# A change to a kernel

A Trainium2 kernel in Tile for eight cores. Each change is traced through the code before it is run; then its result is given, and at the end why.

## The inputs

From the reference program:

~~~python
kernel_name = 'mk_prb_d2_jaxref_r8_179cee'
~~~

The reference program's inputs, by name, type and shape, before any split over the cores:

~~~text
L0_attn_x: bfloat16 [4, 1024, 128]
L0_attn_w_kv_down: bfloat16 [128, 128]
L0_attn_w_kv_up: bfloat16 [128, 2048]
L0_attn_w_q: bfloat16 [128, 1024]
L0_attn_w_out: bfloat16 [1024, 128]
L0_ffn_w_gate: bfloat16 [352, 128]
L0_ffn_w_up: bfloat16 [352, 128]
L0_ffn_w_down: bfloat16 [128, 352]
L1_attn_wq: bfloat16 [128, 128]
L1_attn_bq: bfloat16 [128]
L1_attn_wk: bfloat16 [128, 128]
L1_attn_bk: bfloat16 [128]
L1_attn_wv: bfloat16 [128, 128]
L1_attn_bv: bfloat16 [128]
L1_attn_wo: bfloat16 [128, 128]
L1_attn_bo: bfloat16 [128]
L1_attn_rel_bias: bfloat16 [32, 16]
L1_ffn_W1: bfloat16 [512, 128]
L1_ffn_b1: bfloat16 [512]
L1_ffn_W2: bfloat16 [128, 512]
L1_ffn_b2: bfloat16 [128]
~~~

## The kernel

This version passes the check below. Parts that the changes do not touch are left out, as marked.

~~~python
import numpy as np
from concourse import bass, mybir
from concourse.libnrt import (
    PhysicalAddress,
    get_dma_mask_from_physical,
    logical_to_physical_core_id,
    TRN2_NUM_CORES_PER_NODE as NODE,
)
AF = mybir.ActivationFunctionType
ALU = mybir.AluOpType
AX = mybir.AxisListType
F32, F16, BF, U32, I32 = (mybir.dt.float32, mybir.dt.float16, mybir.dt.bfloat16, mybir.dt.uint32, mybir.dt.int32)
GROUPS = [list(range(8))]
NEG = -1.0e30
S8 = float(np.sqrt(8.0))
EXPMASK = 0x7F800000
SHIFT = 25.0
RC_HI, RC_LO = 1e27, 1e-35
def input_shard_spec():
    b = ("core_a", "core_b")
    return {
        "L0_attn_x": (b, None, None),
        "L0_attn_w_q": (None, "hbm"),
        "L0_attn_w_out": ("hbm", None),
        "L0_ffn_w_gate": ("hbm", None),
        "L0_ffn_w_up": ("hbm", None),
        "L0_ffn_w_down": (None, "hbm"),
    }
def _phys(arm, rank):
    base = arm.logical - arm.logical % 8
    return logical_to_physical_core_id((base + rank) % NODE, arm.node_id_4, trn_type="TRN2")
def _route(arm, dst_rank):
    pd = _phys(arm, dst_rank)
    return dict(
        dma_engine_mask=get_dma_mask_from_physical(arm.pa.phys % NODE, pd),
        pid=PhysicalAddress.from_phys(pd).pnc,
        routing_id=arm.pa.rid,
    )
def _n_engines(arm, src, dst):
    return bin(get_dma_mask_from_physical(_phys(arm, src), _phys(arm, dst))).count("1")
def _buckets():
    r = np.arange(-127, 257)
    n = r
    nf = np.maximum(n, 1).astype(np.float32)
    large = 16 + (np.log(nf / np.float32(16)) / np.float32(np.log(8.0)) * np.float32(16)).astype(np.int32)
    large = np.minimum(large, 31)
    return np.maximum(np.where(n < 16, n, large), 0)
def kernel(tc, ins, outs):
    nc = tc.nc
    out = outs[0]
    mm = nc.tensor.matmul
    V, A, G = nc.vector, nc.scalar, nc.gpsimd
    import ml_dtypes
    eye = np.eye(128)
    kk, qq = np.meshgrid(np.arange(128), np.arange(128), indexing="ij")
    mT = np.where(kk > qq, NEG, 0.0)
    c_f32 = nc.inline_tensor(eye.astype(np.float32), name="c_eye32")
    c_f16 = nc.inline_tensor(eye.astype(np.float16), name="c_eye16")
    fl = eye[::-1]
    c_flip = nc.inline_tensor(np.concatenate([fl, np.roll(fl, 64, 0)], 1).astype(np.float16), name="c_flip")
    c_bf = nc.inline_tensor(np.concatenate([eye, mT, mT.T, np.roll(eye, 64, 0), np.roll(mT, 64, 0)], 1).astype(ml_dtypes.bfloat16), name="c_bf")
    sel = np.zeros((128, 8, 128))
    for p in range(2):
        for h in range(8):
            sel[64 * p + h, h, :] = 1.0
    c_sel = nc.inline_tensor(sel.astype(np.float16), name="c_sel")
    bk = _buckets()
    oh = (np.arange(32)[:, None] == bk[None, :]).astype(np.float32)
    oh[31, :] -= 1.0
    c_oh = nc.inline_tensor(oh.astype(ml_dtypes.bfloat16), name="c_oh")
    qL = np.zeros((5, 4, 4, 32))
    kL = np.zeros((5, 4, 4, 32))
    kL[0, :, :, 8] = 1.0
    for r in range(4):
        qL[1 + r, :, :, 9 + r] = S8
    qR = np.zeros((2, 5, 512))
    kR = np.zeros((5, 1024))
    qR[:, 0] = 1.0
    kR[0] = 1.0
    for r in range(3):
        qR[:, 1 + r, : 128 * (r + 1)] = 1.0
        kR[1 + r, 128 * (r + 1) : 128 * (r + 2)] = 1.0
    qR[0, 4] = 1.0
    kR[4, 512:] = 1.0
    c_qL = nc.inline_tensor(qL.reshape(5, 512).astype(np.float16), name="c_qL")
    c_kL = nc.inline_tensor(kL.reshape(5, 512).astype(np.float16), name="c_kL")
    c_qR = nc.inline_tensor(qR.reshape(10, 512).astype(np.float16), name="c_qR")
    c_kR = nc.inline_tensor(kR.astype(np.float16), name="c_kR")
    vm = np.zeros((128, 2), np.float32)
    for v in range(2):
        vm[(np.arange(128) // 32) % 2 == v, v] = 1.0 / S8
    c_vm = nc.inline_tensor(vm, name="c_vm")
    hf = np.zeros((2, 128, 1), np.float32)
    hf[1] = 1.0
    c_hf = nc.inline_tensor(hf.reshape(256, 1), name="c_hf")
    from contextlib import ExitStack
    with ExitStack() as es:
        cp = es.enter_context(tc.sbuf_pool(name="cp", bufs=1))
        wk2 = es.enter_context(tc.sbuf_pool(name="wk2", bufs=2))
        dr = es.enter_context(tc.tile_pool(name="dr", bufs=1, space=bass.MemoryType.DRAM))
        def T(shape, dt, name, tag=None):
            return cp.tile(shape, dt, name=name, tag=tag or name)
        wt = T([128, 512], BF, "wt")
        G.memset(wt[:], 0.0)
        epst = T([128, 1], F32, "epst")
        G.memset(epst[:], 1e-5)
        mhalf = T([128, 4], F32, "mhalf")
        G.memset(mhalf[:], -0.5)
        xb = T([128, 8, 128], BF, "xb")
        xsrc = ins["L0_attn_x"][:, :, :].rearrange("b (t p) c -> p (b t) c", p=128)
        nc.sync.dma_start(out=xb[:, 0, :], in_=xsrc[:, 0, :])
        id16 = T([128, 128], F16, "id16")
        nc.scalar.dma_start(out=id16[:], in_=c_f16[:, :])
        nc.sync.dma_start(out=xb[:, 1:4, :], in_=xsrc[:, 1:4, :])
        wkvd = T([128, 128], BF, "wkvd")
        nc.scalar.dma_start(out=wkvd[:], in_=ins["L0_attn_w_kv_down"][:, :])
        wq0 = T([128, 512], BF, "wq0")
        nc.scalar.dma_start(out=wq0[:], in_=ins["L0_attn_w_q"][:, :])
        pid_s = nc.sync.partition_id()
        h_s = pid_s % 2
        wkv = T([128, 2, 512], BF, "wkv")
        wsrc = ins["L0_attn_w_kv_up"]
        nc.sync.dma_start(out=wkv[:, 0, :], in_=wsrc[:, bass.ds(h_s * 512, 512)])
        cbf = T([128, 5, 128], BF, "cbf")
        nc.sync.dma_start(out=cbf[:], in_=c_bf[:, :].rearrange("p (a b) -> p a b", a=5))
        idbf, mskT, mskN = cbf[:, 0, :], cbf[:, 1, :], cbf[:, 2, :]
        nc.sync.dma_start(out=xb[:, 4:8, :], in_=xsrc[:, 4:8, :])
        pid_g = nc.gpsimd.partition_id()
        h_g = pid_g % 2
        id32 = T([128, 128], F32, "id32")
        nc.sync.dma_start(out=id32[:], in_=c_f32[:, :])
        nc.sync.dma_start(out=wkv[:, 1, :], in_=wsrc[:, bass.ds(h_s * 512 + 1024, 512)])
        csel = T([128, 8, 128], F16, "csel")
        nc.sync.dma_start(out=csel[:], in_=c_sel[:, :, :])
        wgu = T([88, 4, 128], BF, "wgu")
        nc.sync.dma_start(out=wgu[:, 0:2, :], in_=ins["L0_ffn_w_gate"][:, :].rearrange("(a p) c -> p a c", p=88))
        nc.sync.dma_start(out=wgu[:, 2:4, :], in_=ins["L0_ffn_w_up"][:, :].rearrange("(a p) c -> p a c", p=88))
        wdn = T([128, 176], BF, "wdn")
        nc.sync.dma_start(out=wdn[:], in_=ins["L0_ffn_w_down"][:, :])
        wo0 = T([128, 4, 128], BF, "wo0")
        nc.sync.dma_start(out=wo0[:], in_=ins["L0_attn_w_out"][:, :].rearrange("(c p) n -> p c n", p=128))
        wl1raw = {}
        for nm in ("wq", "wk", "wv", "wo"):
            wl1raw[nm] = T([128, 128], BF, "l1" + nm)
            nc.sync.dma_start(out=wl1raw[nm][:], in_=ins["L1_attn_" + nm][:, :])
        rb = T([32, 16], BF, "rb")
        nc.sync.dma_start(out=rb[:], in_=ins["L1_attn_rel_bias"][:, :])
        coh = T([32, 384], BF, "coh")
        nc.sync.dma_start(out=coh[:], in_=c_oh[:, :])
# ... lines 150 to 159 left out
        bqk = T([1, 2, 128], BF, "bqk")
        nc.sync.dma_start(out=bqk[:, 0, :], in_=ins["L1_attn_bq"][:].unsqueeze(0))
        nc.sync.dma_start(out=bqk[:, 1, :], in_=ins["L1_attn_bk"][:].unsqueeze(0))
        wt1 = T([128, 4, 128], BF, "w1w")
        nc.sync.dma_start(out=wt1[:], in_=ins["L1_ffn_W1"][:, :].rearrange("(c p) n -> p c n", p=128))
        wt2 = T([128, 4, 128], BF, "w2w")
        nc.sync.dma_start(out=wt2[:], in_=ins["L1_ffn_W2"][:, :].rearrange("p (c n) -> p c n", c=4))
        b1 = T([128, 4], BF, "b1")
        bvc = T([128, 1], BF, "bvc")
        bob2 = T([1, 2, 128], BF, "bob2")
        with nc.allow_non_contiguous_dma(reason="bias columns"):
            nc.sync.dma_start(out=b1[:], in_=ins["L1_ffn_b1"][:].rearrange("(c p) -> p c", p=128))
            nc.sync.dma_start(out=bvc[:], in_=ins["L1_attn_bv"][:].unsqueeze(1))
        nc.sync.dma_start(out=bob2[:, 0, :], in_=ins["L1_attn_bo"][:].unsqueeze(0))
        nc.sync.dma_start(out=bob2[:, 1, :], in_=ins["L1_ffn_b2"][:].unsqueeze(0))
        rx = T([128, 8, 128], F16, "rx")
        gat = T([128, 8, 4, 128], BF, "gat")
# ... lines 177 to 188 left out
        def l1_zeros():
            for t in (twq, twk, qLt, kLt, qRt, kRt, *mpad):
                G.memset(t[:], 0.0)
            nc.sync.dma_start(out=qLt[0:5].rearrange("r a b c -> r (a b c)"), in_=c_qL[:, :])
            nc.sync.dma_start(out=kLt[0:5].rearrange("r a b c -> r (a b c)"), in_=c_kL[:, :])
            nc.sync.dma_start(out=qRt[0:5], in_=c_qR[bass.ds(h_s * 5, 5), :])
            nc.sync.dma_start(out=kRt[0:5], in_=c_kR[:, :])
        def l1_ones():
            G.memset(v1[:], 0.0)
            G.memset(v1[:, :, :, 8:9], 1.0)
        def ln_mv(src, n, nm):
            st = T([128, n, 6], F32, nm + "st")
            mv = T([128, n, 2], F32, nm + "mv")
            for t in range(n):
                V.bn_stats(out=st[:, t, :], in_=src(t))
                V.bn_aggr(out=mv[:, t, :], in_=st[:, t, :])
            return mv
        def ln_eps(mv, n, nm):
            v = T([128, n], F32, nm + "v")
            V.tensor_scalar(out=v[:], in0=mv[:, :, 1], scalar1=1e-5, scalar2=None, op0=ALU.add)
            return v
        def ln_rs(mv, n, nm):
            r = T([128, n], F32, nm + "r")
            G.tensor_tensor(out=r[:], in0=ln_eps(mv, n, nm)[:], in1=mhalf[:, 0:n], op=ALU.pow)
            return r
        def quant(x3, P, nb, out3, nm):
            bc = lambda ap: ap.unsqueeze(2).to_broadcast([P, nb, 16])
            sc = T([P, nb], F32, nm + "sc")
            y = wk2.tile([P, nb, 16], F32, tag="qy", name=nm + "y")
            def scale():
                am = T([P, nb], F32, nm + "am")
                V.tensor_reduce(out=am[:], in_=x3, axis=AX.X, op=ALU.max, apply_absolute_value=True)
                V.tensor_scalar(out=sc[:], in0=am[:], scalar1=float(np.float32(1.0 / 6.0)), scalar2=1e-12, op0=ALU.mult, op1=ALU.max)
                rc = T([P, nb], F32, nm + "rc")
                V.tensor_scalar(out=rc[:], in0=sc[:], scalar1=1.0 + 2.0**-22, scalar2=None, op0=ALU.mult)
                V.reciprocal(rc[:], rc[:])
                G.tensor_tensor(out=y[:], in0=x3, in1=bc(rc[:]), op=ALU.mult)
            def round_():
                K = wk2.tile([P, nb, 16], F32, tag="qK", name=nm + "K")
                V.tensor_scalar(out=K[:].bitcast(U32), in0=y[:].bitcast(U32), scalar1=EXPMASK, scalar2=None, op0=ALU.bitwise_and)
                V.tensor_scalar(out=K[:], in0=K[:], scalar1=1.0, scalar2=1.5 * 2.0**22, op0=ALU.max, op1=ALU.mult)
                V.tensor_tensor(out=y[:], in0=y[:], in1=K[:], op=ALU.add)
                V.tensor_tensor(out=y[:], in0=y[:], in1=K[:], op=ALU.subtract)
                G.tensor_tensor(out=out3, in0=y[:], in1=bc(sc[:]), op=ALU.mult)
            return scale, round_
        blk = lambda i: slice(128 * i, 128 * i + 128)
        def warm(o):
            n = o.shape[-1]
            mm(o, wt[:, 0:128], wt[:, 0:n], start=True, stop=True)
        with tc.collective(replica_groups=GROUPS, shared_outs=[rx[:], gat[:]], sems=6) as cc:
            l0 = ExitStack()
            order = lambda: tc.manual_schedule(engines={mybir.EngineType.PE, mybir.EngineType.DVE, mybir.EngineType.Activation})
            ps0 = l0.enter_context(tc.psum_pool(name="ps0", bufs=2))
            pp0 = l0.enter_context(tc.sbuf_pool(name="pp0", bufs=5))
            def big(name):
                return ps0.tile([128, 1024], F32, tag="st", bufs=3, name=name)
            def small(name, dt=F32, tag="m"):
                return ps0.tile([128, 512 if dt == F32 else 1024], dt, tag=tag, bufs=1, name=name)
# ... lines 247 to 249 left out
            latT = T([128, 1024], F16, "latT")
            qT = T([128, 4, 1024], F16, "qT", "qT")
            kT = T([128, 4, 1024], F16, "kT", "kT")
            oT = T([128, 8, 512], F16, "oT")
            tx = T([128, 8, 128], F16, "tx")
# ... lines 255 to 258 left out
            def norm0(ts, mv, r):
                for i, t in enumerate(ts):
                    last = V.tensor_scalar(out=xn16[:, t, :], in0=xb[:, t, :], scalar1=mv[:, i, 0:1], scalar2=r[:, i : i + 1], op0=ALU.subtract, op1=ALU.mult)
                return last
            def norm32(ts, mv, r):
                for i, t in enumerate(ts):
                    G.tensor_scalar(out=xn[:, t, :], in0=xb[:, t, :], scalar1=mv[:, i, 0:1], scalar2=r[:, i : i + 1], op0=ALU.subtract, op1=ALU.mult)
            def copy(eng, out, in_):
                (V.tensor_copy if eng is V else A.copy)(out=out, in_=in_)
            def front_t(t0, n):
                pt = small("pxT", F16)
                for i in range(n):
                    nc.tensor.transpose(pt[:, blk(i)], xn16[:, t0 + i, :], id16[:])
                A.copy(out=xnT[:, toks(t0, n)], in_=pt[:, 0 : 128 * n])
            def front_l(t0, n, eng, pre=0):
                p = small("plat", tag="m" if n == 4 else "po")
                for _ in range(pre):
                    warm(p[:, 0:512])
                mm(p[:, 0 : 128 * n], wkvd[:], xnT[:, toks(t0, n)], start=True, stop=True)
                copy(eng, latT[:, toks(t0, n)], p[:, 0 : 128 * n])
            def front_qk(dst, wsb, src, t0, n, c0, eng, scale=None):
                w = 128 if n == 1 else 512
                m = 512 // w if n == 1 else 2
                p = big("pqk")
                for d in range(m):
                    mm(p[:, w * d : w * d + 128 * n], wsb[:, blk(c0 + d)], src[:, toks(t0, n)], start=True, stop=True)
                o, i = dst[:, c0 : c0 + m, toks(t0, n)], p[:, 0 : w * m].rearrange("p (c n) -> p c n", c=m)[:, :, 0 : 128 * n]
                if scale:
                    A.mul(o, i, scale)
                else:
                    copy(eng, o, i)
            front_q = lambda t0, n, c0: front_qk(qT, wq0, xnT, t0, n, c0, A, 0.125)
            front_k = lambda t0, n, c0, eng: front_qk(kT, wkv[:, 0], latT, t0, n, c0, eng)
            def front_v(t, eng):
                p = big("pv")
                for d in range(2):
                    mm(p[:, half(d)], latT[:, blk(t + d)], wkv[:, 1, :], start=True, stop=True)
                copy(eng, v0[:, t : t + 2, :, 0:64], p[:].rearrange("p (t h d) -> p t h d", t=2, h=8))
            def rows(par):
                return slice(64 * par, 64 * par + 64)
            def normalise(j, po, par, hs):
                V.reciprocal(rcs[:, j, 4 * par : 4 * par + 4], po[:, :, 64])
                V.tensor_tensor(out=o16s[j][:].rearrange("p a b d -> p (a b) d")[:, hs, :], in0=po[:, :, 0:64], in1=rcs[:, j, 4 * par : 4 * par + 4].unsqueeze(2).to_broadcast([128, 4, 64]), op=ALU.mult)
            o16s = {}
            def true_banks(j, par):
                hs = [2 * c + par for c in range(4)]
                off = [(h, i) for h in hs for i in range(j)]
                return [[(h, j) for h in hs]] + [off[4 * b : 4 * b + 4] for b in range(len(off) // 4)]
            def true_max(j):
                mp = wk2.tile([128, 8, 8], F32, tag="mp", name="mp")
                for b in range(j + 1):
                    for par in range(2):
                        bl = true_banks(j, par)[b]
                        tl = big("s")
                        if b == 0:
                            mm(tl[:, 0:512], idbf, mskN.unsqueeze(1).to_broadcast([128, 4, 128]), start=True, stop=False)
                        for n, (h, i) in enumerate(bl):
                            mm(tl[:, blk(n)], qT[rows(par), h // 2, blk(j)], kT[rows(par), h // 2, blk(i)], start=(b > 0 and n == 0), stop=(n == 3))
                        t3 = tl[:, 0:512].rearrange("p (n k) -> p n k", n=4)
                        if b == 0:
                            V.tensor_reduce(out=mp[:, par::2, j], in_=t3, axis=AX.X, op=ALU.max)
                        else:
                            for n, (h, i) in enumerate(bl):
                                V.tensor_reduce(out=mp[:, h, i : i + 1], in_=tl[:, blk(n)], axis=AX.X, op=ALU.max)
                mg = mneg[j % 2]
                V.tensor_reduce(out=mg[:, 0:8], in_=mp[:, :, 0 : j + 1], axis=AX.X, op=ALU.max, negate=True)
                V.tensor_copy(mg[:, 64:72], mg[:, 0:8])
                return mg
            def true_scores(j, mt, par):
                pus = {}
                for b in range(j + 1):
                    bl = true_banks(j, par)[b]
                    tl = big("st")
                    if b == 0:
                        mm(tl[:, 0:512], idbf, mskT.unsqueeze(1).to_broadcast([128, 4, 128]), start=True, stop=False)
                    for n, (h, i) in enumerate(bl):
                        mm(tl[:, blk(n)], kT[rows(par), h // 2, blk(i)], qT[rows(par), h // 2, blk(j)], start=(b > 0 and n == 0), stop=False)
                    for n, (h, i) in enumerate(bl):
                        mm(tl[:, blk(n)], csel[rows(par), h, :], mt[rows(par), :], start=False, stop=(n == 3))
                    pu = wk2.tile([128, 512], BF, tag="put", name="put")
                    A.activation(pu[:], tl[:, 0:512], AF.Exp)
                    for n in range(4):
                        pus[bl[n]] = pu[:, blk(n)]
                return pus
            def true_values(j, par, pus, tag):
                if par == 0:
                    o16s[j] = wk2.tile([128, 2, 4, 64], F16, tag="o16", name="o16")
                po = small("po", tag=tag)
                po3 = po[:, 0:260].rearrange("p (h d) -> p h d", h=4)
                for c in range(4):
                    h = 2 * c + par
                    for i in range(j + 1):
                        mm(po3[:, c, :], pus[(h, i)], v0[:, i, h, :], start=(i == 0), stop=(i == j))
                normalise(j, po3, par, slice(par, 8, 2))
            def transpose_o(j, cs=range(4), tag="m"):
                p = small("poT", F16, tag=tag)
                for c in cs:
                    nc.tensor.transpose(p[:, blk(c)], o16s[j][:, c // 2, 2 * (c % 2) : 2 * (c % 2) + 2, :].rearrange("p a b -> p (a b)") , id16[:])
                sl = slice(128 * cs[0], 128 * cs[-1] + 128)
                V.tensor_copy(oT[:, j, sl], p[:, sl])
            mbig = T([128, 15, 128], BF, "mbig")
            def mask_table():
                G.memset(mbig[:, 0:7, :], 0.0)
                G.tensor_copy(mbig[:, 7, :], mskN)
                G.memset(mbig[:, 8:15, :], NEG)
            def true_pair(j, c):
                qf = wk2.tile([128, 128], F16, tag="qf", bufs=1, name="qf")
                V.tensor_copy(qf[:], qT[:, bass.ds(c, 1), bass.ds(128 * j, 128)].rearrange("p a b -> p (a b)"))
                kf = pp0.tile([128, 1024], F16, tag="pu", name="kf")
                V.tensor_copy(kf[:], kT[:, bass.ds(c, 1), :].rearrange("p a b -> p (a b)"))
                po = small("pof", tag="po")
                po3 = po[:, 0:130].rearrange("p (h d) -> p h d", h=2)
                for par in range(2):
                    tl = big("stf")
                    for b in range(2):
                        mm(tl[:, half(b)], idbf, mbig[:, bass.ds(7 - j + 4 * b, 4), :].rearrange("p a b -> p (a b)"), start=True, stop=False)
                        mm(tl[:, half(b)], qf[rows(par), :], kf[rows(par), half(b)], start=False, stop=True)
                    nm = wk2.tile([128, 1], F32, tag="nmf", name="nmf")
                    V.tensor_reduce(out=nm[:], in_=tl[:], axis=AX.X, op=ALU.max, negate=True)
                    pu = pp0.tile([128, 1024], BF, tag="pu", name="puf")
                    A.activation(pu[:], tl[:], AF.Exp, bias=nm[:, 0:1])
                    pt = small("ptf", BF)
                    for i in range(8):
                        nc.tensor.transpose(pt[:, blk(i)], pu[:, blk(i)], idbf)
                    puT = pp0.tile([128, 1024], BF, tag="pu", name="putf")
                    V.tensor_copy(puT[:], pt[:])
                    for i in range(8):
                        mm(po3[:, par, :], puT[:, blk(i)], v0[:, i, bass.ds(2 * c + par, 1), :].rearrange("p a b -> p (a b)"), start=(i == 0), stop=(i == 7))
                rcf = wk2.tile([128, 2], F32, tag="rcf", name="rcf")
                V.reciprocal(rcf[:], po3[:, :, 64])
                of = wk2.tile([128, 2, 64], F16, tag="of", name="of")
                V.tensor_tensor(out=of[:], in0=po3[:, :, 0:64], in1=rcf[:].unsqueeze(2).to_broadcast([128, 2, 64]), op=ALU.mult)
                p = small("poTf", F16)
                nc.tensor.transpose(p[:, 0:128], of[:].rearrange("p a b -> p (a b)"), id16[:])
                V.tensor_copy(oT[:, bass.ds(j, 1), bass.ds(128 * c, 128)].rearrange("p a b -> p (a b)"), p[:, 0:128])
            def true_finish(j):
                pf = small("pff")
                for c in range(4):
                    mm(pf[:, 0:128], oT[:, bass.ds(j, 1), blk(c)].rearrange("p a b -> p (a b)"), wo0[:, c, :], start=(c == 0), stop=False)
                for a in range(2):
                    mm(pf[:, 0:128], hqT[:, a, bass.ds(128 * j, 128)], wdT[:, a, :], start=False, stop=(a == 1))
                V.tensor_copy(tx[:, bass.ds(j, 1), :].rearrange("p a b -> p (a b)"), pf[:, 0:128])
            pend = []
            pos = {}
            def unit(j, c):
                w = 128 * (j + 1)
                if j < 4:
                    t = big("st")
                    tl = [t[:, 512 * par : 512 * par + 512] for par in range(2)]
                else:
                    tl = [big("st")[:] for _ in range(2)]
                if j < 5:
                    warm(tl[0][:, 0:512])
                for i in range(j + 1):
                    for par in range(2):
                        mm(tl[par][:, blk(i)], kT[rows(par), c, blk(i)], qT[rows(par), c, blk(j)], start=(i % 4 == 0), stop=(i % 4 == 3 and i < j))
                for x in range(2):
                    for par in range(2):
                        mm(tl[par][:, blk(j)], cbf[rows(par), 3 * x, :], cbf[rows(par), 3 * x + 1, :], start=False, stop=(x == 1))
                pu = pp0.tile([128, 2, w], BF, tag="pu", name="pu")
                for par in range(2):
                    h = 2 * c + par
                    A.activation(pu[:, par, :], tl[par][:, 0:w], AF.Exp, bias=nb[:, h : h + 1])
                pend.append((j, c, pu))
            def drain(n=0):
                while len(pend) > n:
                    j, c, pu = pend.pop(0)
                    if c == 0:
                        o16s[j] = wk2.tile([128, 2, 4, 64], F16, tag="o16", name="o16")
                    if c % 2 == 0:
                        pos[j] = small("po", tag="po")
                    po3 = pos[j][:, 0:260].rearrange("p (h d) -> p h d", h=4)
                    for par in range(2):
                        h = 2 * c + par
                        for i in range(j + 1):
                            mm(po3[:, 2 * (c % 2) + par, :], pu[:, par, blk(i)], v0[:, i, h, :], start=(i == 0), stop=(i == j))
                    if c % 2:
                        a = c // 2
                        normalise(j, po3, a, slice(4 * a, 4 * a + 4))
                    if c == 3:
                        late.append(j)
            late = []
            def attend(*todo):
                for j, c, *work in todo:
                    unit(j, c)
                    drain(1)
                    for w in work:
                        w()
                    if late and late[0] < j and c:
                        transpose_o(late.pop(0))
            def residual(sl):
                n = sl.stop - sl.start
                o = bass.ds(h_g * 4 + sl.start, n) if sl.start < 4 else bass.ds(sl.start - h_g * 4, n)
                G.tensor_tensor(out=xs[:, o, :], in0=xb[:, sl, :], in1=tx[:, sl, :], op=ALU.add)
            def finish_mm(pf, j, cs, ffn, first, last):
                todo = [(hqT[:, a, blk(j)], wdT[:, a, :]) for a in range(2) if ffn] + [(oT[:, j, blk(c)], wo0[:, c, :]) for c in cs]
                for n, (l, r) in enumerate(todo):
                    mm(pf, l, r, start=(first and n == 0), stop=(last and n == len(todo) - 1))
            def finish_out(pf, js):
                sl = slice(js[0], js[-1] + 1)
                V.tensor_copy(tx[:, sl, :], pf[:, 0 : 128 * len(js)].rearrange("p (a b) -> p a b", b=128))
                if js[-1] < 7:
                    residual(sl)
            def finish0(*js):
                pf = small("pf")
                for n, j in enumerate(js):
                    finish_mm(pf[:, blk(n)], j, range(4), True, True, True)
                finish_out(pf, js)
            wguq = T([88, 4, 128], F32, "wguq")
            wguT = T([128, 352], F32, "wguT")
            wdq = T([128, 176], F16, "wdq")
            wdT = T([88, 2, 128], F16, "wdT")
            q_wgu = quant(wgu[:].rearrange("p a (n s) -> p (a n) s", s=16), 88, 32, wguq[:].rearrange("p a (n s) -> p (a n) s", s=16), "qwg")
            q_wdn = quant(wdn[:].rearrange("p (n s) -> p n s", s=16), 128, 11, wdq[:].rearrange("p (n s) -> p n s", s=16), "qwd")
            def ffn_wgt():
                p = small("pwg")
                for a in range(4):
                    nc.tensor.transpose(p[:, 88 * a : 88 * a + 88], wguq[:, a, :], id32[0:88, 0:88])
                V.tensor_copy(wguT[:], p[:, 0:352])
            def ffn_wdt():
                p = small("pwd", F16)
                for a in range(2):
                    nc.tensor.transpose(p[0:88, blk(a)], wdq[:, 88 * a : 88 * a + 88], id16[:])
                V.tensor_copy(wdT[:], p[0:88, 0:256].rearrange("p (a b) -> p a b", a=2))
            hqT = T([88, 2, 1024], F16, "hqT")
            fx = {}
            def ffn_x(n):
                xq = fx["xq", n] = wk2.tile([128, 4, 128], F32, tag="xq", bufs=1, name="xq")
                fx["qx", n] = quant(xn[:, 4 * n : 4 * n + 4, :].rearrange("p a (n s) -> p (a n) s", s=16), 128, 32, xq[:].rearrange("p a (n s) -> p (a n) s", s=16), f"qx{n}")
                fx["qx", n][0]()
            def ffn_xt(n):
                xqT = fx["xqT", n] = wk2.tile([128, 512], F32, tag="xqT", bufs=1, name="xqT")
                p = small("pxq")
                for t in range(4):
                    nc.tensor.transpose(p[:, blk(t)], fx["xq", n][:, t, :], id32[:])
                V.tensor_copy(xqT[:], p[:])
                fx["hid", n] = wk2.tile([128, 4, 176], F32, tag="hid", bufs=1, name="hid")
            def ffn_gu(n, t):
                xqT, hid = fx["xqT", n], fx["hid", n]
                p = big("pgu")
                p3 = p[:].rearrange("p (t n) -> p t n", t=2)
                for d in range(2):
                    mm(p3[:, d, 0:352], xqT[:, blk(t + d)], wguT[:], start=True, stop=True)
                th = wk2.tile([128, 2, 176], F32, tag="th", name="th")
                A.activation(th[:], p3[:, :, 0:176], AF.Tanh, scale=0.5)
                sg = wk2.tile([128, 2, 176], F32, tag="sg", name="sg")
                V.scalar_tensor_tensor(out=sg[:], in0=th[:], scalar=1.0, in1=p3[:, :, 0:176], op0=ALU.add, op1=ALU.mult)
                V.scalar_tensor_tensor(out=hid[:, t : t + 2, :], in0=sg[:], scalar=0.5, in1=p3[:, :, 176:352], op0=ALU.mult, op1=ALU.mult)
            def ffn_h(n):
                hq = fx["hq", n] = wk2.tile([128, 4, 176], F16, tag="hq", bufs=1, name="hq")
                fx["qh", n] = quant(fx["hid", n][:].rearrange("p a (n s) -> p (a n) s", s=16), 128, 44, hq[:].rearrange("p a (n s) -> p (a n) s", s=16), f"qh{n}")
                fx["qh", n][0]()
            def ffn_ht(n):
                p = small("phq", F16)
                for a in range(2):
                    for t in range(4):
                        nc.tensor.transpose(p[0:88, blk(4 * a + t)], fx["hq", n][:, t, 88 * a : 88 * a + 88], id16[:])
                V.tensor_copy(hqT[:, :, 512 * n : 512 * n + 512], p[0:88, :].rearrange("p (a n) -> p a n", a=2))
            wl1 = {}
            def l1_weights():
                p = small("pwl", BF)
                for n, nm in enumerate(("wq", "wk", "wv", "wo")):
                    nc.tensor.transpose(p[:, blk(n)], wl1raw[nm][:], idbf)
                p4 = lambda n: p[:, blk(n)].rearrange("p (g i d) -> p g i d", g=4, i=4)
                V.tensor_copy(twq[:, :, :, 0:8], p4(0))
                V.tensor_copy(twk[:, :, :, 0:8], p4(1))
                tvo = T([128, 2, 128], BF, "tvo")
                V.tensor_copy(tvo[:].rearrange("p a b -> p (a b)"), p[:, 256:512])
                wl1["wv"], wl1["wo"] = tvo[:, 0, :], tvo[:, 1, :]
            tab = T([128, 2, 16, 2, 128], F16, "tab")
            tabx = T([128, 2, 16, 128], F16, "tabx")
            def l1_tables():
                p = small("pvec")
                mm(p[0:16, 0:384], rb[:], coh[:], start=True, stop=True)
                vec = T([16, 384], F16, "vec")
                V.tensor_copy(vec[:], p[0:16, 0:384])
                vd = dr.tile([16, 384], F16, name="vd")
                nc.sync.dma_start(out=vd[:], in_=vec[:])
                with nc.allow_non_contiguous_dma(reason="Toeplitz"):
                    for b_, x0 in ((0, 0), (1, 128)):
                        src = bass.AP(tensor=vd[:].tensor, offset=vd[:].offset + x0, ap=[[1, 128], [384, 16], [1, 128]])
# ... lines 540 to 549 left out
            def l1_subdiag():
                for a in range(2):
                    V.tensor_scalar(out=tabx[:, a], in0=tab[:, a, :, 1, :], scalar1=hfl[:, 0:1], scalar2=None, op0=ALU.mult)
            def ternary(w, nm):
                a = T([128, 4, 128], BF, nm + "a")
                s1 = T([128, 1], F32, nm + "s1")
                def asum():
                    V.tensor_reduce(out=s1[:], in_=w[:].rearrange("p a b -> p (a b)"), axis=AX.X, op=ALU.add, apply_absolute_value=True)
                def codes():
                    p = small("pt" + nm)
                    mm(p[:, 0:1], ones32[:], s1[:], start=True, stop=True)
                    th = T([128, 2], F32, nm + "th")
                    V.tensor_scalar(out=th[:, 0:1], in0=p[:, 0:1], scalar1=1.0 / 65536.0, scalar2=1e-8, op0=ALU.mult, op1=ALU.max)
                    V.tensor_scalar(out=th[:, 0:1], in0=th[:, 0:1], scalar1=0.5, scalar2=None, op0=ALU.mult)
                    V.tensor_scalar(out=th[:, 1:2], in0=th[:, 0:1], scalar1=-1.0, scalar2=None, op0=ALU.mult)
                    V.tensor_scalar(out=a[:], in0=w[:], scalar1=th[:, 0:1], scalar2=None, op0=ALU.is_gt)
                    V.scalar_tensor_tensor(out=a[:], in0=w[:], scalar=th[:, 1:2], in1=a[:], op0=ALU.is_lt, op1=ALU.subtract)
                def turn():
                    p = alloc[0]("pu" + nm, BF)
                    for c in range(4):
                        nc.tensor.transpose(p[:, blk(c)], a[:, c, :], idbf)
                    wts[nm] = T([128, 4, 128], BF, nm + "t")
                    V.tensor_scalar(out=wts[nm][:].rearrange("p a b -> p (a b)"), in0=p[:, 0:512], scalar1=-1.0, scalar2=None, op0=ALU.mult)
                return asum, codes, turn
            alloc = [small]
            tern1, tern2 = ternary(wt1, "w1"), ternary(wt2, "w2")
            wts = {}
            b1f = T([128, 4], F32, "b1f")
            G.tensor_copy(b1f[:], b1[:])
            def l1_consts():
                p = alloc[0]("pcr")
                mm(p[0:1, 0:128], bvc[:], wl1["wo"], start=True, stop=True)
                crow = wts["crow"] = T([1, 128], F32, "crow")
                V.tensor_tensor(out=crow[:], in0=p[0:1, 0:128], in1=bob2[:, 0, :], op=ALU.add)
                V.tensor_tensor(out=crow[:], in0=crow[:], in1=bob2[:, 1, :], op=ALU.add)
            nb = T([128, 8], F32, "nb")
            run = lambda f, *a: (lambda: f(*a))
            def first_tile():
                pus = [true_scores(0, mt0, par) for par in range(2)]
                true_values(0, 0, pus[0], "po")
                true_values(0, 1, pus[1], "m")
                late.append(0)
            with tc.manual_schedule(engines={mybir.EngineType.PE, mybir.EngineType.Activation, mybir.EngineType.DVE, mybir.EngineType.Pool}):
                w = big("warm")
                expt = T([128, 1], F32, "expt")
                A.activation(expt[:], epst[:], AF.Exp)
# ... lines 596 to 599 left out
                norm0([0], mvA, rA)
                front_t(0, 1)
                front_l(0, 1, A)
                mvB = ln_mv(lambda t: xb[:, 1 + t, :], 3, "lnB")
# ... lines 604 to 606 left out
                norm0([1, 2, 3], mvB, rB)
                mg0 = true_max(0)
                front_t(1, 3)
                front_l(1, 3, A, 2)
                front_q(1, 3, 0)
                front_k(1, 3, 0, A)
                p = small("pm", F16)
                nc.tensor.transpose(p[:, 0:128], mg0[:], id16[:])
                cmin = T([8, 1], F32, "cmin")
                V.tensor_reduce(out=cmin[:], in_=p[0:8, 0:128], axis=AX.X, op=ALU.min)
                dg = T([8, 8], F32, "dg")
                V.tensor_scalar(out=dg[:], in0=id32[0:8, 0:8], scalar1=cmin[:, 0:1], scalar2=None, op0=ALU.mult)
                mt0 = wk2.tile([128, 128], F16, tag="mt", name="mt")
                V.tensor_copy(mt0[:], p[:, 0:128])
                p = small("pcb")
                mm(p[:, 0:8], ones32[0:8, :], dg[:], start=True, stop=True)
                V.tensor_scalar(out=nb[:], in0=p[:, 0:8], scalar1=SHIFT, scalar2=None, op0=ALU.add)
                mvC = ln_mv(lambda t: xb[:, 4 + t, :], 4, "lnC")
                rC = ln_rs(mvC, 4, "lnC")
                front_v(0, V)
                last = norm0([4, 5, 6, 7], mvC, rC)
                norm32([0], mvA, rA)
                norm32([1, 2, 3], mvB, rB)
                norm32([4, 5, 6, 7], mvC, rC)
            with tc.issue_after(last.ins), tc.manual_schedule(engines={mybir.EngineType.PE, mybir.EngineType.Activation, mybir.EngineType.Pool}):
                attend(
                    (1, 0, run(front_q, 1, 3, 2)),
                    (1, 1, run(front_k, 1, 3, 2, V)),
                    (1, 2, first_tile, run(front_v, 2, A)),
                    (1, 3, run(front_t, 4, 4), q_wgu[0]),
                    (2, 0, run(front_l, 4, 4, A), q_wgu[1]),
                    (2, 1, run(front_q, 4, 4, 0), run(front_k, 4, 4, 0, V)),
                    (2, 2, run(front_q, 4, 4, 2), q_wdn[0], l1_zeros),
                    (2, 3, run(front_k, 4, 4, 2, V)),
                    (3, 0, run(front_v, 4, A), ffn_wgt),
                    (3, 1, run(ffn_x, 0)),
                    (3, 2, run(front_v, 6, V), q_wdn[1]),
                    (3, 3, l1_tables, lambda: fx["qx", 0][1]()),
                    (4, 0, l1_weights, run(ffn_x, 1)),
                    (4, 1, mask_table),
                    (4, 2, run(ffn_xt, 0), lambda: fx["qx", 1][1]()),
                    (4, 3, run(ffn_gu, 0, 0)),
                    (5, 0, run(ffn_gu, 0, 2), tern1[0]),
                    (5, 1, run(ffn_h, 0), l1_ones),
                    (5, 2, run(ffn_xt, 1), l1_subdiag),
                    (5, 3, run(ffn_gu, 1, 0), ffn_wdt),
                    (6, 0, run(ffn_gu, 1, 2), tern1[1]),
                    (6, 1, lambda: fx["qh", 0][1]()),
                    (6, 2, run(ffn_h, 1), tern1[2]),
                    (6, 3, run(ffn_ht, 0), tern2[0]),
                    (7, 0, run(finish0, 0, 1, 2, 3), lambda: fx["qh", 1][1]()),
                    (7, 1),
                    (7, 2, tern2[1]),
                    (7, 3, run(ffn_ht, 1), run(transpose_o, 7, (0, 1))),
                )
                drain()
                ext = T([128, 2], F32, "ext")
                V.tensor_reduce(out=ext[:, 0:1], in_=rcs[:].rearrange("p a b -> p (a b)"), axis=AX.X, op=ALU.max)
                V.tensor_reduce(out=ext[:, 1:2], in_=rcs[:].rearrange("p a b -> p (a b)"), axis=AX.X, op=ALU.min)
                pf = small("pf")
                for n, j in enumerate((4, 5, 6)):
                    finish_mm(pf[:, blk(n)], j, range(4), True, True, True)
                pf7 = big("pf7")
                finish_mm(pf7[:, 0:128], 7, (0, 1), True, True, False)
                transpose_o(7, (2, 3), "po")
                bad = T([128, 1], F32, "bad")
                V.tensor_scalar(out=bad[:], in0=ext[:, 0:1], scalar1=RC_HI, scalar2=None, op0=ALU.is_gt)
                V.scalar_tensor_tensor(out=bad[:], in0=ext[:, 1:2], scalar=RC_LO, in1=bad[:], op0=ALU.is_lt, op1=ALU.add)
                finish_out(pf, (4, 5, 6))
                p = big("pbad")
                mm(p[0:1, 0:1], bad[:], ones32[:, 0:1], start=True, stop=True)
                nbad = T([1, 1], I32, "nbad")
                V.tensor_copy(nbad[:], p[0:1, 0:1])
                finish_mm(pf7[:, 0:128], 7, (2, 3), False, False, True)
                finish_out(pf7, (7,))
            w1t = wts["w1"]
            rv = nc.values_load(nbad[0:1, 0:1], min_val=0, max_val=256)
            with tc.If(rv > 0):
                with tc.For_i(1, 8, 1) as j:
                    with tc.For_i(0, 4, 1) as c:
                        true_pair(j, c)
                    true_finish(j)
                residual(slice(0, 4))
                residual(slice(4, 7))
            for arm in tc.SwitchCoreId([mybir.EngineType.Pool], n=4 * NODE):
                d = 4 * ((arm.logical % 8) ^ 1) % 8
                for n in range(2):
# ... lines 694 to 701 left out
            def big1(name="d", dt=F32):
                return ps1.tile([128, 1024 if dt == F32 else 2048], dt, tag="d", bufs=3, name=name)
            def misc(name, dt=F32):
                return ps1.tile([128, 512 if dt == F32 else 1024], dt, tag="m", bufs=1, name=name)
            x1 = T([128, 8, 128], F32, "x1", "x32")
            xm16 = T([128, 8, 128], F16, "xm16", "x16")
            xmT = T([128, 1024], F16, "xmT", "xT")
            q1 = T([128, 2, 4, 512], F16, "q1", "qT")
            k1 = T([128, 4, 1024], F16, "k1", "kT")
            g1 = T([128, 4, 512], BF, "g1")
            qaug = {}
            def ln1(n):
# ... lines 714 to 717 left out
                else:
# ... lines 719 to 722 left out
                    A.activation(expt1[:], sd[:, 0:1], AF.Gelu)
                for i, t in enumerate(ts):
                    last = V.tensor_scalar(out=xm16[:, t, :], in0=x1[:, t, :], scalar1=mv[:, i, 0:1], scalar2=r[:, i : i + 1], op0=ALU.subtract, op1=ALU.mult)
                return last
            def turn1(n):
                pt = misc("pxmT", F16)
                for i in range(4):
                    nc.tensor.transpose(pt[:, blk(i)], xm16[:, 4 * n + i, :], id16[:])
                for i in range(2):
                    A.copy(out=xmT[:, 512 * n + 256 * i : 512 * n + 256 * i + 256], in_=pt[:, 256 * i : 256 * i + 256])
            def const_q(g, p):
                mm(p[:, 0:512], qLt[:, g].rearrange("p a b -> p (a b)"), qRt[:], start=True, stop=False)
            def const_k(g, n, p):
                s = slice(512 * n, 512 * n + 512)
                mm(p[:, 0:512], kLt[:, g].rearrange("p a b -> p (a b)"), kRt[:, s], start=True, stop=False)
            def proj_q(g, where=None, ready=False):
                p = where or misc("pq1")
                if not ready:
                    const_q(g, p)
                mm(p[:, 0:512], twq[:, g].rearrange("p a b -> p (a b)"), xmT[:, 0:512], start=False, stop=True)
                split = [lambda v=v: A.activation(q1[:, v, g, :], p[:, 0:512], AF.Copy, scale=vmask[:, v : v + 1]) for v in range(2)]
                split[0]()
                if ready:
                    return split[1]
                split[1]()
            def proj_k(g, n, where=None, ready=False):
                p = where or misc("pk1")
                s = slice(512 * n, 512 * n + 512)
                if not ready:
                    const_k(g, n, p)
                mm(p[:, 0:512], twk[:, g].rearrange("p a b -> p (a b)"), xmT[:, s], start=False, stop=True)
                A.copy(out=k1[:, g, s], in_=p[:, 0:512])
            def ffn1(c):
                p = big1("ph1")
                for d in range(2):
                    mm(p[:, 512 * d : 512 * d + 512], w1t[:, c + d, :], xmT[:, 0:512], start=True, stop=True)
                for d in range(2):
                    A.activation(g1[:, c + d, :], p[:, 512 * d : 512 * d + 512], AF.Gelu, bias=b1f[:, c + d : c + d + 1])
            def values1():
                p = big1("pv1")
                for t in range(8):
                    mm(p[:, blk(t)], xmT[:, blk(t)], wl1["wv"], start=(t % 4 == 0), stop=(t % 4 == 3))
                A.copy(out=v1[:, :, :, 0:8], in_=p[:].rearrange("p (t h d) -> p t h d", t=8, h=16))
            def rw(i):
                return slice(32 * i, 32 * i + 32)
            def rw2(u):
                return slice(64 * u, 64 * u + 64)
            def sub(t, r, x, h):
                return tab[r, x, h, 1, :] if t else tabx[r, x, h, :]
# ... lines 772 to 775 left out
            def maxes(d, pre=0):
# ... lines 777 to 779 left out
                if (v, n, tt) == (0, 0, 0):
                    mps[s_] = wk2.tile([128, 2, 4, 2], F32, tag="mp1", name="mp1")
                tl = big1()
                bd = {t: "d", (t - 1) % 8: "s"}
                hit = [k for k in bd if k // 4 == n]
                def scores():
                    for _ in range(pre):
                        warm(tl[:, 0:512])
                    for u in range(2):
                        mm(tl[:, 512 * u : 512 * u + 512], q1[rw2(u), v, g, blk(t)], k1[rw2(u), g, 512 * n : 512 * n + 512], start=True, stop=(not hit))
                def band():
                    for m, k in enumerate(hit):
                        for x in range(2):
                            for u in range(2):
                                h = 4 * g + 2 * u + v
                                r = rw2(u)
                                tb = tab[r, x, h, 0, :] if bd[k] == "d" else sub(t, r, x, h)
                                c = 64 * (x == u)
                                o = 512 * u + 128 * (k % 4) + c
                                mm(tl[:, o : o + 64], tb, flip[r, x, c : c + 64], start=False, stop=(x == 1 and m == len(hit) - 1))
                    V.tensor_reduce(out=mps[s_][:, tt, v::2, n], in_=tl[:].rearrange("p (u k) -> p u k", u=2), axis=AX.X, op=ALU.max)
                return scores, band
            def augment_max(s_, v):
                V.tensor_reduce(out=mpad[s_ % 2][:, v, :, v::2, 8], in_=mps[s_][:, :, v::2, :], axis=AX.X, op=ALU.max, negate=True)
            def augment(s_, v):
                tp, g = steps[s_]
                p = misc("pma")
                mm(p[:, 0:256], id16[:], q1[:, v, g, 256 * tp : 256 * tp + 256], start=True, stop=False)
                for tt in range(2):
                    mm(p[:, blk(tt)], mpad[s_ % 2][:, v, tt].rearrange("p a b -> p (a b)"), id16[:], start=False, stop=(tt == 1))
                qa = qaug[s_, v] = wk2.tile([128, 256], F16, tag="qa", bufs=4, name="qa")
                A.copy(out=qa[:], in_=p[:, 0:256])
            def exps(a):
# ... lines 813 to 815 left out
                qa = qaug[s_, v]
                tl = big1()
                todo = []
                for e in range(2):
# ... lines 820 to 826 left out
                def scores():
                    for e in range(2):
                        k = 2 * kk + e
                        for u in range(2):
                            mm(tl[:, 512 * u + 256 * e : 512 * u + 256 * e + 256], k1[rw2(u), g, blk(k)], qa[rw2(u), :], start=(e == 0), stop=(e == 1 and not todo))
                def band():
                    for n, (a0, a1, f) in enumerate(todo):
                        for x in range(2):
                            for u in range(2):
                                r = rw2(u)
                                mm(tl[:, 512 * u + a0 : 512 * u + a1], flip[r, x, :], f(r, x, 4 * g + 2 * u + v), start=False, stop=(x == 1 and n == len(todo) - 1))
                    pu = pp1.tile([128, 1024], BF, tag="pu1", name="pu1")
                    A.activation(pu[:], tl[:], AF.Exp)
                    for u in range(2):
                        for e in range(2):
                            pts[s_, 2 * u + v, 2 * kk + e] = pu[:, 512 * u + 256 * e : 512 * u + 256 * e + 256]
                return scores, band
            def values(s_, kk, heads=range(4)):
                g = steps[s_][1]
                if s_ % 2 == 0 and kk == 0 and s_ // 2 not in po1:
                    po1[s_ // 2] = ps1.tile([128, 512], F32, tag="o", bufs=1, name="po1")
                o = po1[s_ // 2][:, 256 * (s_ % 2) : 256 * (s_ % 2) + 256]
                for e in range(2):
                    k = 2 * kk + e
                    for i in heads:
                        mm(o[rw(i), :], v1[:, k, 4 * g + i, :], pts.pop((s_, i, k)), start=(k == 0), stop=(k == 7), tile_position=(0, 32 * i))
            oTs = {}
            def out_a(s_):
                o = po1[s_ // 2][:, 256 * (s_ % 2) : 256 * (s_ % 2) + 256]
                oTs[s_] = wk2.tile([128, 256], BF, tag="oTs", name="oTs")
                A.copy(out=oTs[s_][:], in_=o)
            def out_b(s_):
                tp, g = steps[s_]
                if g == 0:
                    o16s1[tp] = wk2.tile([128, 2, 16, 8], F16, tag="o161", name="o161")
# ... lines 862 to 866 left out
                rc = wk2.tile([128, 2, 4], F32, tag="rc1", name="rc1")
# ... lines 868 to 871 left out
            def fin1(tp, deep=False):
# ... lines 873 to 879 left out
                oT1 = wk2.tile([128, 256], F16, tag="oT1", name="oT1")
# ... lines 881 to 890 left out
                yield
            def fin_ffn(tp, pf):
                for tt in range(2):
                    for c in range(4):
                        mm(pf[:, blk(tt)], g1[:, c, blk(2 * tp + tt)], wts["w2"][:, c, :], start=(tt + c == 0), stop=False)
                    mm(pf[:, blk(tt)], ones32[0:1, :], wts["crow"][:], start=False, stop=False)
            def send(tp, y):
                for arm in tc.SwitchCoreId([mybir.EngineType.Pool], n=4 * NODE):
                    rank = arm.logical % 8
                    cc.remote_dma(gat[:, rank, 2 * tp : 2 * tp + 2, :], y[:].rearrange("p (a b) -> p a b", a=2), remote_sem=cc.sems[1 + tp], **_route(arm, 0))
                    if rank == 0:
                        cc.wait_inc(cc.sems[1 + tp], sum(_n_engines(arm, r, 0) for r in range(8)), acquire=[gat[:]])
                for tt in range(2):
                    (nc.sync, nc.scalar if tp else nc.sync)[tt].dma_start(
                        out=out[:, :, :].rearrange("b (h t p) c -> p (b h) t c", h=2, p=128)[:, :, 2 * tp + tt, :],
                        in_=gat[:, :, 2 * tp + tt, :],
                    )
            LEAD = 7
# ... lines 909 to 929 left out
                    def after_max(d):
                        if d % 4 == 3:
                            augment_max(d // 8, (d // 4) % 2)
                    def both_k(g):
                        p = big1("pk1")
                        for n in range(2):
                            proj_k(g, n, p[:, half(n)])
# ... lines 937 to 997 left out
~~~

## The check

Each version is built for the chip and then run in the instruction-level simulator with its race detector on. The run must end, and the outputs must be finite and agree with the reference within bounds. A version can fail by a data race, a semaphore race, a deadlock, NaN or inf, wrong values, a read of memory that it has not written, or a refusal by the build. The simulator fills memory that was never written with NaN and refuses most reads of bytes that still belong to an earlier tile. Tile gives a tile its slot at its first write; tiles of one tag take their slots in the order in which the code first writes them, while other ready work may be reordered; a deadlock over slots is found when the kernel is built.

## Change 1, to the kernel above

~~~diff
--- before.py
+++ after.py
@@ -58,7 +58,7 @@
     c_f16 = nc.inline_tensor(eye.astype(np.float16), name="c_eye16")
     fl = eye[::-1]
     c_flip = nc.inline_tensor(np.concatenate([fl, np.roll(fl, 64, 0)], 1).astype(np.float16), name="c_flip")
-    c_bf = nc.inline_tensor(np.concatenate([eye, mT, mT.T, np.roll(eye, 64, 0), np.roll(mT, 64, 0)], 1).astype(ml_dtypes.bfloat16), name="c_bf")
+    c_bf = nc.inline_tensor(np.concatenate([eye, mT, mT.T], 1).astype(ml_dtypes.bfloat16), name="c_bf")
     sel = np.zeros((128, 8, 128))
     for p in range(2):
         for h in range(8):
@@ -121,8 +121,8 @@
         wkv = T([128, 2, 512], BF, "wkv")
         wsrc = ins["L0_attn_w_kv_up"]
         nc.sync.dma_start(out=wkv[:, 0, :], in_=wsrc[:, bass.ds(h_s * 512, 512)])
-        cbf = T([128, 5, 128], BF, "cbf")
-        nc.sync.dma_start(out=cbf[:], in_=c_bf[:, :].rearrange("p (a b) -> p a b", a=5))
+        cbf = T([128, 3, 128], BF, "cbf")
+        nc.sync.dma_start(out=cbf[:], in_=c_bf[:, :].rearrange("p (a b) -> p a b", a=3))
         idbf, mskT, mskN = cbf[:, 0, :], cbf[:, 1, :], cbf[:, 2, :]
         nc.sync.dma_start(out=xb[:, 4:8, :], in_=xsrc[:, 4:8, :])
         pid_g = nc.gpsimd.partition_id()
@@ -411,14 +411,13 @@
                     warm(tl[0][:, 0:512])
                 for i in range(j + 1):
                     for par in range(2):
-                        mm(tl[par][:, blk(i)], kT[rows(par), c, blk(i)], qT[rows(par), c, blk(j)], start=(i % 4 == 0), stop=(i % 4 == 3 and i < j))
-                for x in range(2):
-                    for par in range(2):
-                        mm(tl[par][:, blk(j)], cbf[rows(par), 3 * x, :], cbf[rows(par), 3 * x + 1, :], start=False, stop=(x == 1))
+                        mm(tl[par][:, blk(i)], kT[rows(par), c, blk(i)], qT[rows(par), c, blk(j)], start=(i % 4 == 0), stop=(i % 4 == 3 or i == j))
                 pu = pp0.tile([128, 2, w], BF, tag="pu", name="pu")
                 for par in range(2):
                     h = 2 * c + par
                     A.activation(pu[:, par, :], tl[par][:, 0:w], AF.Exp, bias=nb[:, h : h + 1])
+                d = pu[:, :, blk(j)]
+                G.affine_select(out=d, in_=d, pattern=[[0, 2], [1, 128]], base=0, channel_multiplier=-1, compare_op=ALU.is_ge, fill=0.0)
                 pend.append((j, c, pu))
             def drain(n=0):
                 while len(pend) > n:
@@ -441,10 +440,10 @@
             def attend(*todo):
                 for j, c, *work in todo:
                     unit(j, c)
-                    drain(1)
+                    drain(2)
                     for w in work:
                         w()
-                    if late and late[0] < j and c:
+                    if late and late[0] < j and c > 1:
                         transpose_o(late.pop(0))
             def residual(sl):
                 n = sl.stop - sl.start
@@ -628,12 +627,12 @@
                 norm32([0], mvA, rA)
                 norm32([1, 2, 3], mvB, rB)
                 norm32([4, 5, 6, 7], mvC, rC)
-            with tc.issue_after(last.ins), tc.manual_schedule(engines={mybir.EngineType.PE, mybir.EngineType.Activation, mybir.EngineType.Pool}):
+            with tc.issue_after(last.ins), tc.manual_schedule(engines={mybir.EngineType.PE, mybir.EngineType.Activation}):
                 attend(
                     (1, 0, run(front_q, 1, 3, 2)),
                     (1, 1, run(front_k, 1, 3, 2, V)),
-                    (1, 2, first_tile, run(front_v, 2, A)),
-                    (1, 3, run(front_t, 4, 4), q_wgu[0]),
+                    (1, 2, run(front_v, 2, A)),
+                    (1, 3, first_tile, run(front_t, 4, 4), q_wgu[0]),
                     (2, 0, run(front_l, 4, 4, A), q_wgu[1]),
                     (2, 1, run(front_q, 4, 4, 0), run(front_k, 4, 4, 0, V)),
                     (2, 2, run(front_q, 4, 4, 2), q_wdn[0], l1_zeros),
@@ -657,15 +656,16 @@
                     (7, 0, run(finish0, 0, 1, 2, 3), lambda: fx["qh", 1][1]()),
                     (7, 1),
                     (7, 2, tern2[1]),
-                    (7, 3, run(ffn_ht, 1), run(transpose_o, 7, (0, 1))),
+                    (7, 3, run(ffn_ht, 1)),
                 )
+                pf = big("pf")
+                for n, j in enumerate((4, 5, 6)):
+                    finish_mm(pf[:, blk(n)], j, range(4), True, True, True)
+                transpose_o(7, (0, 1))
                 drain()
                 ext = T([128, 2], F32, "ext")
                 V.tensor_reduce(out=ext[:, 0:1], in_=rcs[:].rearrange("p a b -> p (a b)"), axis=AX.X, op=ALU.max)
                 V.tensor_reduce(out=ext[:, 1:2], in_=rcs[:].rearrange("p a b -> p (a b)"), axis=AX.X, op=ALU.min)
-                pf = small("pf")
-                for n, j in enumerate((4, 5, 6)):
-                    finish_mm(pf[:, blk(n)], j, range(4), True, True, True)
                 pf7 = big("pf7")
                 finish_mm(pf7[:, 0:128], 7, (0, 1), True, True, False)
                 transpose_o(7, (2, 3), "po")
~~~

### Trace

1. Hunks in order.
   - `c_bf` and `cbf` shrink from five blocks to three, with `a=3`.
   - `unit` drops the two diagonal mask matmuls per parity, closes the group with `i == j`, and adds `G.affine_select` on `pu[:, :, blk(j)]`.
   - `attend` uses `drain(2)` and transposes only for `c > 1`.
   - The second `manual_schedule` loses Pool.
   - `first_tile` moves from (1,2) to (1,3).
   - `transpose_o(7, (0, 1))` moves out of the list. `pf` changes from tag `m` to tag `st` and moves ahead of `drain()`.

2. Constants. `idbf, mskT, mskN` are blocks 0, 1 and 2, and `[eye, mT, mT.T]` keeps them there. Does any printed reader still use block 3 or 4? Their only printed readers were `cbf[rows(par), 3 * x, :]` and `cbf[rows(par), 3 * x + 1, :]`, which are removed. The DRAM constant is 128 x 384 and `a=3` gives b=128. Shapes agree.

3. PSUM groups in `unit`.
   - j=1: one `st` tile, parity 0 in bank 0 and parity 1 in bank 1. i=0 has start true, i=1 has stop true (i == j).
   - j=3: i=3 stops once, and `i % 4 == 3` coincides with `i == j`.
   - j=4: i=0..3 fill bank 0 and stop at 3; i=4 starts and stops bank 1.
   - j=7: banks close at 3 and 7.
   
   The Exp reads `tl[par][:, 0:w]`, and columns 0..w-1 are exactly those written for i=0..j. The two parities are row tiles 0 and 64, and they write different banks, which meets the Trainium skill's PSUM rule that different row tiles must not share a bank at once. The warm matmul writes before i=0 and is cleared by its start.

4. Mask direction. `tl` has key on the partition and query on the free axis; the old `mT` was NEG where kk > qq. The select value is 0 + (-1)·p + 0·par + 1·q = q - p, kept when >= 0. At p=5, q=4 the value is -1, giving fill 0; at p=q it is 0, kept. This is the same set, and the old exp(-1e30) was 0 as well.

5. Operand legality. `d` is an SBUF bf16 view [128, 2, 128] of `pu [128, 2, w]`, and blk(j) ends at 128(j+1)=w. GpSimd touches no PSUM here. Each element maps to itself in place, and each Q7 core works on its own 16 partitions. Could an unmasked exponential overflow first? The bias is -max(tile 0) + 25, so a masked score would have to pass that maximum by about 63 to exceed float range. The off-diagonal scores of j >= 1 run under the same bias unmasked, and q is scaled by 0.125. For ordinary drawn inputs such an overflow does not arise.

6. Order of Exp, select and value matmul. ACT writes `pu`, Pool rewrites the diagonal block, and PE reads `pu[:, par, blk(i)]` in `drain`. `pend.append` follows the select in the code, so Tile records write, read-write, read and places the semaphores. Taking Pool out of the manual order changes when the select issues, not these dependences.

7. Slots of `pu`, bufs=5. After a unit, `pend` holds at most 3 before draining and 2 after. Three live of five, so the Exp at the head of ACT never waits on a drain that is later in PE order.

8. `po`, one slot, with `drain(2)`.
   - After unit (1,2): (1,0) drains and takes `po`.
   - After (1,3): (1,1) drains and `normalise` reads `po`. Then `first_tile` takes `po` for parity 0 and `m` for parity 1.
   
   Does `first_tile` land inside an open pair? At (1,2) it would, since (1,1) would still be pending; at (1,3) the pair is closed. Next, (1,2) drains after (2,0) and takes `po` once the tile-0 normalise has read it. At the end `drain()` finishes (7,2) and (7,3), and `transpose_o(7, (2, 3), "po")` follows.

9. `o16`, two slots, taken at the first write, which is `normalise` on odd c.
   - o16s[1] is first written after unit (1,3), then o16s[0] in `first_tile`.
   - `late=[0]` at (1,3), so 0 < 1 and c=3 transposes tile 0 in the same step, after `front_t` has used `m`.
   - Tile 1 enters `late` after (2,1). At c=1 the new condition withholds it; at (2,2) it is transposed.
   - o16s[2] is first written after (2,3), later than that transpose.
   - Middle: tile 4 is late after (5,1), transposed at (5,2), and o16s[5] is written after (5,3).
   - Last: tile 6 is late after (7,1), transposed at (7,2), and o16s[7] is written after (7,3).
   
   No writer waits on a transpose that comes later on PE.

10. Readers of `oT`. `finish0(0..3)` at (7,0) needs tile 3, transposed at (4,2). The moved `finish_mm` for 4, 5, 6 needs tiles transposed at (5,2), (6,2) and (7,2), plus `hqT` columns 512 to 895, written by `ffn_ht(1)` in (7,3). All precede it in the code.

11. Moved `transpose_o(7, (0, 1))` before `drain()`: is the a=0 half written? After unit (7,3), `drain(2)` leaves (7,2) and (7,3), so (7,1) has drained and `normalise` wrote heads 0..3, which are `o16s[7][:, 0]`. The transpose reads `c // 2` = 0 only. Written.

12. `st`, three slots, at the tail. `pf` takes one and frees it at `finish_out(pf, (4, 5, 6))`. `pf7` takes a second, `pbad` a third. The (7,3) score tiles are released by Exps that wait only on finished matmuls and free `pu` slots. `pf[:, 0:384]` lies in one bank and its three groups run one after another, so a later start clears no unfinished group. The per-partition total stays 12 + 2 + 2 = 16 KiB.

13. First uses of `v0`. Values of (1,0) need tiles 0 and 1, from `front_v(0, V)`. (2,0) needs tile 2, from `front_v(2, A)` at (1,2). (4,0) needs tile 4, from (3,0), and the later drain only delays the reads. `mt0` and `csel` are written before the list starts.

14. Pool freed from manual order, with `quant` using `qy` and `qK`, two slots each. The internals are printed: y of qwg is released by `q_wgu[1]` at (2,0) before qwd at (2,2) and qx0 at (3,1). The first-write order within a tag stays that of the code. The `issue_after` edge concerns DVE, since `last` is a Vector instruction. No cycle appears.

15. Weighing. No fault was found. The riskiest new access is Pool's in-place select on `pu` between ACT's write and PE's read. It is closed by `pend.append((j, c, pu))` coming after the select, with Tile ordering the three. The remaining doubt is the builder's acceptance of the zero-step pattern `[[0, 2], [1, 128]]`, and scheduling with Pool released. A pass is forecast.

Verdict before the run: it passes the check (chance of passing: 84 in 100).

### Result

The version passed the check.

## Why change 1 passed

A near version deadlocked:

~~~text
concourse.bass_interp.DeadlockException: Deadlock detected!
Tile po_437 (needed by I-438, InstMatmult from kernel.py::351) is waiting for a slot of tag 'po' (without tag= or offset=, a tile's tag is its name) of pool 'ps0' (bufs=1); all of that tag's slots are held by po_407.
Tile xq_799 (needed by I-887, InstTensorTensor from kernel.py::232) is waiting for a slot of tag 'xq' (without tag= or offset=, a tile's tag is its name) of pool 'wk2' (bufs=1); all of that tag's slots are held by xq_668.
If the tiles on a line above must be live at the same time, raise bufs= for their tag or give some of them another tag.
[cut]
~~~

From that version to this one:

~~~diff
--- before.py
+++ after.py
@@ -444,5 +444,5 @@
                     for w in work:
                         w()
-                    if late and late[0] < j and c:
+                    if late and late[0] < j and c > 1:
                         transpose_o(late.pop(0))
             def residual(sl):
@@ -632,6 +632,6 @@
                     (1, 0, run(front_q, 1, 3, 2)),
                     (1, 1, run(front_k, 1, 3, 2, V)),
-                    (1, 2, first_tile, run(front_v, 2, A)),
-                    (1, 3, run(front_t, 4, 4), q_wgu[0]),
+                    (1, 2, run(front_v, 2, A)),
+                    (1, 3, first_tile, run(front_t, 4, 4), q_wgu[0]),
                     (2, 0, run(front_l, 4, 4, A), q_wgu[1]),
                     (2, 1, run(front_q, 4, 4, 0), run(front_k, 4, 4, 0, V)),
@@ -657,13 +657,14 @@
                     (7, 1),
                     (7, 2, tern2[1]),
-                    (7, 3, run(ffn_ht, 1), run(transpose_o, 7, (0, 1))),
+                    (7, 3, run(ffn_ht, 1)),
                 )
+                pf = big("pf")
+                for n, j in enumerate((4, 5, 6)):
+                    finish_mm(pf[:, blk(n)], j, range(4), True, True, True)
+                transpose_o(7, (0, 1))
                 drain()
                 ext = T([128, 2], F32, "ext")
                 V.tensor_reduce(out=ext[:, 0:1], in_=rcs[:].rearrange("p a b -> p (a b)"), axis=AX.X, op=ALU.max)
                 V.tensor_reduce(out=ext[:, 1:2], in_=rcs[:].rearrange("p a b -> p (a b)"), axis=AX.X, op=ALU.min)
-                pf = small("pf")
-                for n, j in enumerate((4, 5, 6)):
-                    finish_mm(pf[:, blk(n)], j, range(4), True, True, True)
                 pf7 = big("pf7")
                 finish_mm(pf7[:, 0:128], 7, (0, 1), True, True, False)
~~~

The easiest break was the single `po` slot, now that `drain(2)` leaves two units pending. Units of one row share a tile in pairs: `pos[j] = small("po", tag="po")` at even c, `normalise` at odd c. After unit (1,2) only (1,0) has drained, so row 1's tile is half filled and (1,1) must still write it.

The near version ran `first_tile` there. Its `true_values(0, 0, pus[0], "po")` needs the slot. The release needs (1,1)'s matmuls and `normalise`, and those matmuls stand later in PE's manual order. The message states this: `po_437`, needed by a matmul, waits while `po_407` holds the only slot. Line 351 is the matmul of `true_values`, which in the printed code only `first_tile` calls, so `po_437` is tile 0's tile and `po_407` is row 1's. The `xq_799` line is likely a consequence: `xq_668` is freed by the transposes in `ffn_xt(0)`, behind the stuck matmul on PE.

This version moves the call to `(1, 3, first_tile, run(front_t, 4, 4), q_wgu[0])`. After unit (1,3), (1,1) has drained and `normalise` has read the tile. The kernel before the change could run `first_tile` at (1,2), since `drain(1)` had already drained (1,1).

The deciding rule, one slot with PE held to code order, comes from the code and the message. Tile found the cycle while building, so no program existed.

The trace in hindsight. Step 8 decided it. It asked whether `first_tile` lands "inside an open pair", answered that at (1,2) it would, since (1,1) would still be pending, and closed on (1,3); that is the near version's fault. Step 15 ranked the Pool select as the riskiest access, while the near run points to the `po` slot. Step 14's "No cycle appears" did not trace `xq`: its second first write, in the rounding at (4,2), follows `ffn_xt(0)` in the same entry, so it holds. The pass settles step 15's open doubts for the build and the simulator: the pattern `[[0, 2], [1, 128]]` and Pool freed from manual order. A chip run is not run.

To carry over. When a software pipeline on a manually ordered engine gets one stage deeper, recheck for each single-slot tag whether work placed between stages asks for the slot while a multi-step accumulation still holds it and its closing instructions come later on that engine.
